# A change to a kernel

A Trainium2 kernel in raw Bass. Each change is traced through the code before it is run; then its result is given, and at the end why.

## The inputs

From the reference program:

~~~python
kernel_name = 'mk_conv_attn_hybrid_d2_conv_nchw384_r4_2e5aeb'
~~~

The reference program's inputs, by name, type and shape:

~~~text
x: float32 [32, 96, 32, 32]
L0_conv_qkv_w: float32 [96, 288]
L0_conv_proj_w: float32 [96, 96]
L0_conv_proj_b: float32 [96]
L0_conv_ln_g: float32 [96]
L0_conv_ln_b: float32 [96]
L0_conv_fc1_w: float32 [96, 384]
L0_conv_fc1_b: float32 [384]
L0_conv_fc2_w: float32 [384, 96]
L0_conv_fc2_b: float32 [96]
L1_attn_Wk: float32 [96, 96]
L1_attn_Wq: float32 [96, 96]
L1_attn_Wv: float32 [96, 96]
L1_attn_Wp: float32 [96, 96]
L1_attn_bp: float32 [96]
L1_ffn_W1: float32 [384, 96]
L1_ffn_b1: float32 [384]
L1_ffn_W2: float32 [96, 384]
L1_ffn_b2: float32 [96]
~~~

## The kernel

This version passes the check below. Parts that the changes do not touch are left out, as marked.

~~~python
import concourse.bass as bass
from concourse import mybir
from contextlib import ExitStack
import math
FP32 = mybir.dt.float32
BF16 = mybir.dt.bfloat16
U32 = mybir.dt.uint32
ALU = mybir.AluOpType
ACT = mybir.ActivationFunctionType
AX = mybir.AxisListType
BATCH, C, SIDE = 32, 96, 32
L = SIDE * SIDE
P = 128
TILES = L // P
BANK = 512
HIDDEN = 4 * C
CHUNKS = HIDDEN // P
# ... lines 18 to 24 left out
STACK = 6 * HD
GROUPS = 5
GB = BATCH // GROUPS
QB, QEPS = 128.0, 1e-5
NEG = -1.0e30
def _bcast(ap, axis, n):
    ap = ap.unsqueeze(axis)
    shape = list(ap.shape)
    shape[axis] = n
# ... lines 34 to 37 left out
def _constants(nc, ctx):
    def sb(name, shape, dt=FP32):
        return ctx.enter_context(nc.sbuf_tensor(name, shape, dt))
# ... lines 41 to 59 left out
    w["w2"] = sb("w2", [P, CHUNKS, C])
    w["b2"] = sb("b2", [C, 1])
    w["eps"] = sb("eps", [P, 1])
    return w
def prepare(nc, w, A):
    ctx = ExitStack()
    with ctx:
        def sb(name, shape, dt=FP32):
            return ctx.enter_context(nc.sbuf_tensor(name, shape, dt))
        def sem(name):
            return ctx.enter_context(nc.semaphore(name))
# ... lines 71 to 96 left out
        bank = [ctx.enter_context(nc.psum_tensor(f"prep{i}", [P, BANK], FP32)) for i in range(8)]
# ... lines 98 to 122 left out
        with nc.Block() as block:
# ... lines 124 to 207 left out
                    link(dve.tensor_tensor(w["w2"][:, :, c2], z2[:, :, c2], n2[:, :, c2], ALU.subtract))
            @block.tensor
            def _(pe):
# ... lines 211 to 222 left out
                for k in range(CHUNKS):
                    mm = pe.transpose(bank[7][:, k * C:(k + 1) * C], w2_raw[:, k * P:(k + 1) * P], idn[0:C, 0:C])
# ... lines 225 to 231 left out
def _pipeline(eng, body, items, stages, unroll):
    first = -(-(stages + 2) // unroll) * unroll
# ... lines 234 to 246 left out
def conv_block(nc, w, x_in, x1, rows):
    with ExitStack() as ctx:
        def sb(name, shape, dt=FP32):
            return ctx.enter_context(nc.sbuf_tensor("cb_" + name, shape, dt))
        def sem(name):
            return ctx.enter_context(nc.semaphore("cb_" + name))
        X = sb("x", [C, 2, L])
        XR = sb("x_again", [C, 2, L])
        X1 = sb("x1", [C, 2, L])
        XS = sb("xs", [C, 2, L])
# ... lines 257 to 260 left out
        QKV = sb("qkv", [P, 2, TILES, 4 * C])
# ... lines 262 to 268 left out
        KH = sb("k_hat", [P, 2, TILES, C])
        XN = sb("xn", [P, 2, TILES, C])
# ... lines 271 to 276 left out
        OH = sb("o_hat", [P, TILES, C])
        AM = sb("attn_matrix", [C, C])
        MM = sb("query_matrix", [C, C])
        XNT = sb("xn_t", [C, L])
        OHT = sb("o_hat_t", [C, L])
# ... lines 282 to 292 left out
        pq, pt, pf, po = (ctx.enter_context(nc.psum_tensor("cb_ps_" + n, [P, 2 * BANK], FP32))
                          for n in ("qkv", "turn", "hidden", "out"))
        KV, M_, G_ = po[0:C, 0:C], po[0:C, C:2 * C], po[0:C, 2 * C:2 * C + 3]
# ... lines 296 to 304 left out
        S = {n: sem(n) for n in names}
        def halves(ps):
            return ps[:, :].rearrange("p (a n) -> p a n", a=2)[:, :, 0:4 * C]
        with nc.Block() as block:
            @block.sync
            def _(sp):
                def body(i, r, lap, on):
                    if on(0):
                        _above(sp.wait_ge, S["xs_ready"], i - 1)
                        sp.dma_start(X[:, r, :], x_in[i]).then_inc(x_loaded[r], 16)
                    if on(3):
                        _above(sp.wait_ge, S["x1_ready"], i - 4)
                        sp.dma_start(XR[:, (r + 1) % 2, :], x_in[i - 3]).then_inc(xr_loaded[(r + 1) % 2], 16)
                    if on(4):
                        sp.wait_ge(S["x1_ready"], i - 3)
                        sp.dma_start(x1[i - 4], X1[:, r, :]).then_inc(x1_stored[r], 16)
                    if on(7):
                        sp.wait_ge(S["low_ready"], i - 6)
                        sp.dma_start(rows[i - 7].rearrange("(t p) n -> p t n", p=P),
                                     PK[:, (r + 1) % 2, :, :].rearrange("p (t j) n -> p t (j n)", j=HEADS)
                                     ).then_inc(rows_stored[(r + 1) % 2], 16)
# ... lines 326 to 330 left out
            def _(dve):
                def body(i, r, lap, on):
# ... lines 333 to 336 left out
                    if on(0):
                        dve.wait_ge(x_loaded[r], _dmas(lap, r, 0, 2))
                        for a in range(2):
                            dve.bn_stats(STATS[:, a, :], X[:, r, a * BANK:(a + 1) * BANK]).then_inc(S["bn_parts"], 1)
                        dve.wait_ge(S["bn_parts"], 2 * i + 2)
                        _above(dve.wait_ge, S["g_done"], i)
                    if on(2):
                        dve.wait_ge(S["kv_done"], i - 1)
                        dve.tensor_tensor(AM[:, :], KV, w["head_blocks"][:, :], ALU.mult).then_inc(S["a_ready"], 1)
                    if on(0):
                        dve.bn_aggr(MV[:, 0:2], STATS[:, :, :]).then_inc(S["bn_done"], 1)
                        dve.wait_ge(S["bn_done"], i + 1)
                        dve.scalar_tensor_tensor(out=MV[:, 2:3], in0=MV[:, 0:1], scalar=MV[:, 0:1], in1=MV[:, 1:2],
                                                 op0=ALU.mult, op1=ALU.add).then_inc(S["mv_ready"], 1)
                    if on(3):
                        dve.wait_ge(S["o_squares"], i - 2)
                        dve.tensor_reduce(OS[:, :], OSQ[:, :, :].rearrange("p t (h d) -> p (t h) d", d=LIN_DIM),
                                          AX.X, ALU.add).then_inc(S["o_sums"], 1)
# ... lines 355 to 357 left out
                    if on(0):
# ... lines 359 to 361 left out
                        dve.scalar_tensor_tensor(out=GV[:, 0:1], in0=GS[:, 0:1], scalar=GS[:, 0:1], in1=GS[:, 2:3],
                                                 op0=ALU.mult, op1=ALU.subtract).then_inc(S["gn_var"], 1)
# ... lines 364 to 366 left out
                    if on(5):
# ... lines 368 to 372 left out
                        dve.tensor_tensor(AQK[:, :, :, :].rearrange("p (t j) s d -> p t (j s d)", j=HEADS),
                                          AQKV[:, q, :, 0:2 * C], _bcast(ASC[:, q, :], 2, 2 * C),
                                          ALU.mult).then_inc(S["qk_ready"], 1)
# ... lines 376 to 379 left out
                    if on(1):
                        dve.wait_ge(S["squares"], 2 * i)
                        dve.tensor_reduce(VS[:, :], SQ[:, :, 2 * C:3 * C], AX.X, ALU.add)
                        dve.tensor_reduce(NS[:, :, :],
                                          SQ[:, :, 0:2 * C].rearrange("p t (h d) -> p t h d", d=LIN_DIM),
                                          AX.X, ALU.add).then_inc(S["norm_sums"], 1)
# ... lines 386 to 389 left out
                        dve.tensor_tensor(XN[:, q, :, :], QKV[:, q, :, 3 * C:4 * C], _bcast(XRS[:, :], 2, C),
                                          ALU.mult).then_inc(S["xn_ready"], 1)
                        dve.tensor_tensor(KH[:, q, :, :].rearrange("p t (h d) -> p t h d", d=LIN_DIM),
                                          QKV[:, q, :, C:2 * C].rearrange("p t (h d) -> p t h d", d=LIN_DIM),
                                          _bcast(KR[:, :, :], 3, LIN_DIM), ALU.mult).then_inc(S["khat_ready"], 1)
                    if on(3):
# ... lines 396 to 399 left out
                        dve.scalar_tensor_tensor(out=X1[:, q, :], in0=po[0:C, :], scalar=w["out_bias"][:, 0:1],
                                                 in1=XR[:, q, :], op0=ALU.add, op1=ALU.add).then_inc(S["x1_ready"], 1)
                    if on(2):
# ... lines 403 to 405 left out
                        dve.scalar_tensor_tensor(out=O[:, :, :].rearrange("p (a t) c -> p a (t c)", a=2),
                                                 in0=QV[:, r, :, :].rearrange("p (a t) c -> p a (t c)", a=2),
                                                 scalar=0.5, in1=halves(pf), op0=ALU.mult,
                                                 op1=ALU.add).then_inc(S["o_ready"], 1)
                    if on(0):
# ... lines 411 to 414 left out
                        dve.tensor_scalar(XS[:, r, :], X[:, r, :], GS[:, 0:1], GV[:, 2:3], ALU.subtract,
                                          ALU.mult).then_inc(S["xs_ready"], 1)
                _pipeline(dve, body, BATCH, 7, 2)
            @block.gpsimd
            def _(pool):
                def body(i, r, lap, on):
                    q = (r + 1) % 2
                    if on(3):
                        pool.wait_ge(S["o_scale"], i - 2)
                        _above(pool.wait_ge, S["oht_psum"], i - 3)
                        pool.tensor_tensor(OH[:, :, :].rearrange("p t (h d) -> p (t h) d", d=LIN_DIM),
                                           O[:, :, :].rearrange("p t (h d) -> p (t h) d", d=LIN_DIM),
                                           _bcast(OI[:, :], 2, LIN_DIM), ALU.mult).then_inc(S["ohat_ready"], 1)
                    if on(5):
                        pool.wait_ge(S["a_scale"], i - 4)
                        _above(pool.wait_ge, rows_stored[q], _dmas(lap, r, 7, 2))
                        v = PK[:, q, :, PW:PW + HD].bitcast(FP32).rearrange("p (t j) d -> p t j d", j=HEADS)
                        pool.tensor_tensor(v, AQKV[:, q, :, 2 * C:3 * C].rearrange("p t (j d) -> p t j d", d=HD),
                                           _bcast(_bcast(ASC[:, q, :], 2, HEADS), 3, HD),
                                           ALU.mult).then_inc(S["v_ready"], 1)
                        pool.wait_ge(S["high_ready"], i - 4)
                        _above(pool.wait_ge, S["low_ready"], i - 5)
                        pool.tensor_tensor(AR1[:, :, :, :], AQK[:, :, :, :], part(q, 0),
                                           ALU.subtract).then_inc(S["rest_ready"], 1)
                    if on(1):
                        pool.wait_ge(S["norm_roots"], 2 * i)
                        pool.tensor_tensor(QV[:, q, :, :].rearrange("p t (h d) -> p t h d", d=LIN_DIM),
                                           QKV[:, q, :, 2 * C:3 * C].rearrange("p t (h d) -> p t h d", d=LIN_DIM),
                                           _bcast(NR[:, q, :, 0:8], 3, LIN_DIM), ALU.mult).then_inc(S["qv_ready"], 1)
                _pipeline(pool, body, BATCH, 7, 2)
            @block.scalar
            def _(act):
                def body(i, r, lap, on):
# ... lines 448 to 484 left out
                    if on(1):
                        act.wait_ge(S["norm_sums"], i)
                        act.activation(VR[:, :], VS[:, :], ACT.Sqrt, bias=w["eps"][:, 0:1],
                                       scale=1.0 / C).then_inc(S["norm_roots"], 1)
                        act.activation(NR[:, q, :, :], NS[:, :, :], ACT.Sqrt).then_inc(S["norm_roots"], 1)
                    if on(2):
                        for k in range(CHUNKS):
                            for a in range(2):
                                act.wait_ge(S["fc1_psum"], 6 * (i - 2) + 2 * k + a + 1)
                                act.activation(HT[:, r, k, a * BANK:(a + 1) * BANK], pf[:, a * BANK:(a + 1) * BANK],
                                               ACT.Silu, bias=w["fc1_bias"][:, k:k + 1]).then_inc(S["hid_ready"], 1)
                    if on(4):
                        for t in range(TILES):
# ... lines 498 to 501 left out
                            act.activation(AQKV[:, r, t, :], pq[:, (t % 2) * BANK:(t % 2) * BANK + 3 * C], ACT.Copy)
                            act.activation(ASQ[:, t, :], pq[:, (t % 2) * BANK + 3 * C:(t % 2) * BANK + 4 * C],
                                           ACT.Square).then_inc(S["a_copied"], 1)
                _pipeline(act, body, BATCH, 7, 2)
            @block.tensor
            def _(pe):
                def hidden(i, k):
                    for a in range(2):
                        if k:
                            pe.wait_ge(S["hid_ready"], 6 * (i - 2) + 2 * k + a - 1)
                        pe.matmul(pf[:, a * BANK:(a + 1) * BANK], w["fc1"][:, k * P:(k + 1) * P],
                                  XNT[:, a * BANK:(a + 1) * BANK], start=True, stop=True).then_inc(S["fc1_psum"], 1)
                def body(i, r, lap, on):
                    q = (r + 1) % 2
                    if on(2):
                        pe.wait_ge(S["xn_ready"], i - 1)
                        _above(pe.wait_ge, S["oht_ready"], i - 3)
                        for t in range(TILES):
                            mm = pe.transpose(pt[0:C, t * P:(t + 1) * P], XN[:, r, t, :], w["ident"][:, :])
                        mm.then_inc(S["xnt_psum"], 1)
# ... lines 522 to 524 left out
                    if on(2):
                        for t in range(TILES):
                            mm = pe.matmul(KV, KH[:, r, t, :], QKV[:, r, t, 2 * C:3 * C], start=(t == 0),
                                           stop=(t == TILES - 1))
                        mm.then_inc(S["kv_done"], 1)
# ... lines 530 to 533 left out
                    if on(1):
                        pe.wait_ge(S["xs_ready"], i)
                        for t in range(TILES):
                            if t >= 2:
                                pe.wait_ge(S["qkv_copied"], 8 * (i - 1) + t - 1)
                            elif on(5):
                                pe.wait_ge(S["a_copied"], 8 * (i - 5) + t + 7)
                            elif on(2):
                                pe.wait_ge(S["qkv_copied"], 8 * (i - 1) + t - 1)
                            pe.matmul(pq[:, (t % 2) * BANK:(t % 2) * BANK + 4 * C], XS[:, q, t * P:(t + 1) * P],
# ... lines 544 to 548 left out
                    if on(3):
# ... lines 550 to 552 left out
                        for t in range(TILES):
                            mm = pe.transpose(pt[0:C, t * P:(t + 1) * P], OH[:, t, :], w["ident"][:, :])
                        mm.then_inc(S["oht_psum"], 1)
# ... lines 556 to 559 left out
                    if on(3):
                        if on(2):
                            pe.wait_ge(S["m_ready"], i - 1)
                        for a in range(2):
                            half = slice(a * BANK, (a + 1) * BANK)
                            for k in range(CHUNKS):
                                pe.matmul(po[0:C, half], w["fc2"][:, k, :], HT[:, q, k, half], start=(k == 0),
# ... lines 567 to 569 left out
                            mm = pe.matmul(po[0:C, half], w["proj"][:, :], OHT[:, half], start=False, stop=True)
                        mm.then_inc(S["out_done"], 1)
# ... lines 572 to 574 left out
                    if on(4):
                        for t in range(TILES):
                            if t >= 2:
                                pe.wait_ge(S["a_copied"], 8 * (i - 4) + t - 1)
                            elif on(1):
                                pe.wait_ge(S["qkv_copied"], 8 * (i - 1) + t + 7)
                            elif on(5):
                                pe.wait_ge(S["a_copied"], 8 * (i - 5) + t + 7)
                            pe.matmul(pq[:, (t % 2) * BANK:(t % 2) * BANK + 4 * C], X1[:, r, t * P:(t + 1) * P],
                                      w["w_attn"][:, :], start=True, stop=True).then_inc(S["a_psum"], 1)
                    if on(2):
                        pe.wait_ge(S["m_ready"], i - 1)
                        pe.wait_ge(S["hid_ready"], 6 * (i - 1))
                        for t in range(TILES):
                            c0 = (t // 4) * BANK + (t % 4) * C
                            mm = pe.matmul(pf[:, c0:c0 + C], XS[:, r, t * P:(t + 1) * P], MM[:, :], start=True,
                                           stop=True)
                        mm.then_inc(S["u_done"], 1)
                _pipeline(pe, body, BATCH, 7, 2)
def _score_units():
    units = [[(0, 0, BANK, 0)], [(0, BANK, BANK, 0)]]
    for kb in range(1, TILES // 2 + 1):
        q0 = kb * P
        units.append([(kb, q0, BANK, 0)])
        rest = L - q0 - BANK
        if rest:
            other = TILES - kb
            units.append([(kb, q0 + BANK, rest, 0), (other, other * P, kb * P, rest)])
    return units
def causal_attention(nc, w, rows, att):
    scale = C ** -0.5
    UNITS = _score_units()
    NU = len(UNITS)
    QUNITS = [(qb, k0, min(BANK, (qb + 1) * P - k0)) for qb in range(TILES)
              for k0 in range(0, (qb + 1) * P, BANK)]
    NQ = len(QUNITS)
    SLOTS = 4
    RING = 3
    QBANKS, KBANKS = 3, 2
    LAG = 2
    VW = 32
    QG = P // VW
    with ExitStack() as ctx:
        def sb(name, shape, dt=FP32):
            return ctx.enter_context(nc.sbuf_tensor("at_" + name, shape, dt))
        def pb(name, shape, dt=FP32):
            return ctx.enter_context(nc.psum_tensor("at_ps_" + name, shape, dt))
        def sem(name):
            return ctx.enter_context(nc.semaphore("at_" + name))
        ST = sb("stacks", [P, SLOTS, TILES, PW + PACK + PW], U32)
        V = sb("v", [P, SLOTS, TILES, VW])
        QT = sb("q_t", [P, SLOTS, L], BF16)
        KT = sb("k_t", [P, SLOTS, L], BF16)
        MX = sb("unit_max", [P, TILES, 2])
        NM = sb("neg_max", [P, TILES])
        MP = sb("max_parts", [P, TILES, 32], BF16)
        PR = sb("probs", [P, RING, BANK])
        RC = sb("recip", [P, TILES])
        ONE = sb("one", [P, 1, 1])
        OT = sb("out_t", [P, 2 * P])
        AT = sb("att", [P, SLOTS, TILES, HD])
        pq = pb("queries", [P, QBANKS, BANK])
        pk = pb("keys", [P, KBANKS, BANK])
        pv = pb("values", [P, BANK])
        turned = pb("turn", [P, L], BF16)
        po = pb("out", [P, BANK])
# ... lines 641 to 643 left out
        stored = [sem(f"stored{i}") for i in range(SLOTS)]
        names = ("set_up zeros_set one_set max_set parts_set spread q_turned k_turned q_ready k_ready q_scores unit_max head_max "
                 "max_high max_parts max_turned max_ready k_scores probs values out_copied out_turned recip out_ready").split()
        S = {n: sem(n) for n in names}
# ... lines 648 to 653 left out
        with nc.Block() as block:
            @block.sync
            def _(sp):
                def body(i, r, lap, on):
                    if on(0):
                        _above(sp.wait_ge, S["k_turned"], i - SLOTS + 1)
                        _above(sp.wait_ge, S["spread"], i - SLOTS + 1)
                        sp.dma_start(ST[:, r, :, PW:PW + PACK], src[i]).then_inc(loaded[r], 16)
                    if on(5):
                        q = (r - 5) % SLOTS
                        sp.wait_ge(S["out_ready"], i - 4)
                        sp.dma_start(dst[i - 5], AT[:, q, :, :]).then_inc(stored[q], 16)
                _pipeline(sp, body, NHEADS, 6, SLOTS)
                for r in range(SLOTS):
                    sp.wait_ge(stored[r], 16 * (NHEADS // SLOTS))
            @block.gpsimd
            def _(pool):
# ... lines 671 to 675 left out
                def body(i, r, lap, on):
                    if on(0):
                        pool.wait_ge(loaded[r], _dmas(lap, r, 0, SLOTS))
                        _above(pool.wait_ge, S["values"], NU * (i - SLOTS + 1))
                        v = ST[:, r, :, 2 * PW:2 * PW + HD].bitcast(FP32)
                        pool.tensor_tensor(V[:, r, :, 0:HD], v, ONE[:, :, :].broadcast_to([P, TILES, HD]), ALU.mult)
                        ks, qs = k_stack(r), q_stack(r)
                        pool.tensor_copy(ks[:, :, 0:2 * HD], ks[:, :, 3 * HD:5 * HD])
                        pool.tensor_copy(ks[:, :, 2 * HD:3 * HD], ks[:, :, 3 * HD:4 * HD])
                        pool.tensor_copy(qs[:, :, 3 * HD:4 * HD], qs[:, :, HD:2 * HD])
                        high = qs[:, :, 0:HD].rearrange("p t (m d) -> p t m d", m=1)
                        pool.tensor_copy(qs[:, :, 4 * HD:6 * HD].rearrange("p t (m d) -> p t m d", m=2),
                                         high.broadcast_to([P, TILES, 2, HD])).then_inc(S["spread"], 1)
                _pipeline(pool, body, NHEADS, 5, SLOTS)
            @block.tensor
            def _(pe):
                pe.wait_ge(S["set_up"], 2)
                def turn_q(i, r):
                    pe.wait_ge(S["spread"], i + 1)
                    _above(pe.wait_ge, S["max_ready"], i - 1)
                    for t in range(TILES):
                        mm = pe.transpose(turned[0:STACK, t * P:(t + 1) * P], q_stack(r)[:, t, :], w["ident_bf"][:, :])
                    mm.then_inc(S["q_turned"], 1)
                def turn_k(i, r):
                    pe.wait_ge(S["q_ready"], i + 1)
                    for t in range(TILES):
                        mm = pe.transpose(turned[0:STACK, t * P:(t + 1) * P], k_stack(r)[:, t, :], w["ident_bf"][:, :])
                    mm.then_inc(S["k_turned"], 1)
                def turn_max(h, last):
# ... lines 705 to 707 left out
                    for t in range(TILES):
                        mm = pe.transpose(turned[96:128, t * P:(t + 1) * P], MP[:, t, :], w["ident_bf"][:, :])
                    mm.then_inc(S["max_turned"], 1)
                def turn_out(h):
                    pe.wait_ge(S["out_copied"], h + 1)
                    _above(pe.wait_ge, S["out_ready"], h)
                    for a in range(2):
                        mm = pe.transpose(po[:, a * P:(a + 1) * P], OT[:, a * P:(a + 1) * P], w["ident"][:, :])
                    mm.then_inc(S["out_turned"], 1)
                def query_scores(h, slot, u):
# ... lines 718 to 723 left out
                    mm = pe.matmul(pq[:, u % QBANKS, 0:n], QT[0:STACK, slot, qb * P:(qb + 1) * P],
                                   KT[0:STACK, slot, k0:k0 + n], start=True, stop=True)
                    if diag:
                        mm = pe.matmul(pq[:, u % QBANKS, n - P:n], w["ident_bf"][:, :], w["mask_queries"][:, :],
                                       start=False, stop=True, skip_group_check=True)
                    mm.then_inc(S["q_scores"], 1)
                def key_scores(h, slot, u):
# ... lines 731 to 733 left out
                    for kb, q0, n, c0 in UNITS[u]:
                        diag = q0 == kb * P
                        mm = pe.matmul(pk[:, (slot * NU + u) % KBANKS, c0:c0 + n], KT[:, slot, kb * P:(kb + 1) * P],
                                       QT[:, slot, q0:q0 + n], start=True, stop=True)
                        if diag:
                            mm = pe.matmul(pk[:, (slot * NU + u) % KBANKS, c0:c0 + P], w["ident_bf"][:, :], w["mask_keys"][:, :],
                                           start=False, stop=True, skip_group_check=True)
                    mm.then_inc(S["k_scores"], 1)
                def values(h, slot, u):
# ... lines 743 to 745 left out
                    for kb, q0, n, c0 in UNITS[u]:
                        for b in range(n // P):
                            qb = q0 // P + b
                            row, col = VW * (qb % QG), P * (qb // QG)
                            mm = pe.matmul(out_t[row:row + VW, col:col + P], V[:, slot, kb, :],
                                           PR[:, u % RING, c0 + b * P:c0 + (b + 1) * P],
                                           start=(u == 0 and b < QG), stop=True, skip_group_check=True)
                    mm.then_inc(S["values"], 1)
                def body(i, r, lap, on):
                    nq = 0
                    for u in range(NU):
                        if u == 1 and on(3):
                            turn_max(i - 3, not on(2))
                        if on(2):
                            want = -(-NQ * (u + 1) // NU)
                            while nq < want:
                                query_scores(i - 2, (r - 2) % SLOTS, nq)
                                nq += 1
                        back = 3 if u >= LAG else 4
                        if on(back):
                            key_scores(i - back, (r - back) % SLOTS, (u - LAG) % NU)
                        back = 3 if u >= 2 * LAG else 4
                        if on(back):
                            values(i - back, (r - back) % SLOTS, (u - 2 * LAG) % NU)
                        if u == 3 and on(1):
                            turn_q(i - 1, (r - 1) % SLOTS)
                        if u == 5 and on(4):
                            turn_out(i - 4)
                        if u == 6 and on(1):
                            turn_k(i - 1, (r - 1) % SLOTS)
                _pipeline(pe, body, NHEADS, 5, SLOTS)
            @block.scalar
            def _(act):
                def body(i, r, lap, on):
                    q = (r - 1) % SLOTS
                    for u in range(NU):
                        back = 3 if u >= LAG else 4
                        if on(back):
                            v = (u - LAG) % NU
                            act.wait_ge(S["k_scores"], NU * (i - back) + v + 1)
                            _above(act.wait_ge, S["values"], NU * (i - back) + v - RING + 1)
                            act.activation(PR[:, v % RING, :], pk[:, ((r - back) % SLOTS * NU + v) % KBANKS, :], ACT.Exp,
                                           scale=scale).then_inc(S["probs"], 1)
                        if u == 3 and on(1):
                            act.wait_ge(S["q_turned"], i)
                            act.activation(QT[0:STACK, q, :], turned[0:STACK, :], ACT.Copy).then_inc(S["q_ready"], 1)
                        if u == 6 and on(1):
                            act.wait_ge(S["k_turned"], i)
                            act.activation(KT[0:STACK, q, :], turned[0:STACK, :], ACT.Copy).then_inc(S["k_ready"], 1)
                _pipeline(act, body, NHEADS, 5, SLOTS)
            @block.vector
            def _(dve):
# ... lines 798 to 804 left out
                def body(i, r, lap, on):
                    for u, (qb, k0, n) in enumerate(QUNITS):
                        if on(2):
                            dve.wait_ge(S["q_scores"], NQ * (i - 2) + u + 1)
                            dve.tensor_reduce(MX[:, qb, k0 // BANK:k0 // BANK + 1], pq[:, u % QBANKS, 0:n], AX.X,
                                              ALU.max).then_inc(S["unit_max"], 1)
                        if u == 1 and on(3):
                            dve.wait_ge(S["max_turned"], i - 2)
                            dve.tensor_copy(QT[96:128, (r - 3) % SLOTS, :], turned[96:128, :]
                                            ).then_inc(S["max_ready"], 1)
                        if u == 6 and on(4):
                            dve.wait_ge(S["values"], NU * (i - 3))
                            dve.tensor_copy(OT[:, :], out_t).then_inc(S["out_copied"], 1)
                        if u == 9 and on(4):
                            dve.wait_ge(S["out_turned"], i - 3)
                            dve.reciprocal(RC[:, :], out_ps[:, :, HD]).then_inc(S["recip"], 1)
                            dve.wait_ge(S["recip"], i - 3)
                            _above(dve.wait_ge, stored[r], _dmas(lap, r, 8, SLOTS))
                            dve.tensor_tensor(AT[:, r, :, :], out_ps[:, :, 0:HD], _bcast(RC[:, :], 2, HD),
                                              ALU.mult).then_inc(S["out_ready"], 1)
                    if on(2):
                        dve.wait_ge(S["unit_max"], NQ * (i - 1))
                        dve.tensor_reduce(NM[:, :], MX[:, :, :], AX.X, ALU.max, negate=True).then_inc(S["head_max"], 1)
                        dve.wait_ge(S["head_max"], i - 1)
                        _above(dve.wait_ge, S["max_turned"], i - 2)
                        dve.tensor_copy(MP[:, :, 0], NM[:, :]).then_inc(S["max_high"], 1)
                        dve.wait_ge(S["max_high"], i - 1)
                        dve.tensor_tensor(MP[:, :, 1], NM[:, :], MP[:, :, 0],
                                          ALU.subtract).then_inc(S["max_parts"], 1)
                _pipeline(dve, body, NHEADS, 5, SLOTS)
def project_and_ffn(nc, w, att, x1, y_out):
    LIMIT = QB - QEPS
    REST = BATCH - GROUPS * GB
    with ExitStack() as ctx:
        def sb(name, shape, dt=FP32):
            return ctx.enter_context(nc.sbuf_tensor("ff_" + name, shape, dt))
        def sem(name):
            return ctx.enter_context(nc.semaphore("ff_" + name))
        AR = sb("att_rows", [P, 2, TILES, C])
        X1 = sb("x1", [C, 2, L])
        AT = sb("att_t", [C, L])
        X2 = sb("x2", [C, GB, L])
        SQ = sb("squares", [P, TILES, C])
        VS = sb("var_sums", [P, TILES])
        VR = sb("var_roots", [P, TILES])
        SCALE = sb("scale", [P, TILES])
        XN = sb("xn", [P, 2, TILES, C])
        XNT = sb("xn_t", [C + 1, L])
# ... lines 853 to 859 stand in the diff
                          for n in ("turn", "out", "centred", "hidden"))
        xc = pc[:, :].rearrange("p (a n) -> p a n", a=2)[:, :, 0:4 * C]
        a_loaded = [sem(f"att_loaded{i}") for i in range(2)]
        x_loaded = [sem(f"x1_loaded{i}") for i in range(2)]
        stored = [sem(f"stored{i}") for i in range(2)]
        names = ("ones_set att_turned att_copied y_done x2_ready xc_done squares var_sums var_roots scale xn_ready "
                 "xn_turned xnt_ready y1_psum y1_copied y1_max max1 all_max1 scale1 gelu h_ready y2_psum y2_ready "
# ... lines 867 to 875 stand in the diff
                def load(j, entry):
# ... lines 877 to 899 stand in the diff
            def _(pe):
                pe.wait_ge(S["ones_set"], 2)
                def body(g, n, size):
                    full = size == GB
                    def hidden(j, k):
                        for a in range(2):
                            if k or j:
                                pe.wait_ge(S["y1_copied"], 6 * n(j) + 2 * k + a - 1)
# ... lines 908 to 918 stand in the diff
                    for j in range(size + 2):
                        if full and j >= 2:
                            pe.wait_ge(S["xn_ready"], n(j - 1))
                            for t in range(TILES):
                                mm = pe.transpose(pt[0:C, t * P:(t + 1) * P], XN[:, j % 2, t, :], w["ident"][:, :])
                            mm.then_inc(S["xn_turned"], 1)
                        if full and 1 <= j <= size:
                            pe.wait_ge(S["x2_ready"], n(j))
                            for t in range(TILES):
                                c0 = (t // 4) * BANK + (t % 4) * C
                                mm = pe.matmul(pc[:, c0:c0 + C], X2[:, j - 1, t * P:(t + 1) * P], w["centre"][:, :],
                                               start=True, stop=True)
                            mm.then_inc(S["xc_done"], 1)
                        if j < size:
                            pe.wait_ge(a_loaded[j % 2], (g * (GB // 2) + (j // 2 + 1)) * 16)
                            if full and j >= 2:
                                pe.wait_ge(S["xnt_ready"], n(j - 1))
# ... lines 936 to 969 stand in the diff
                def body(g, n, size):
                    full = size == GB
                    for j in range(size + 2):
                        if full and j >= 2:
                            act.wait_ge(S["xn_turned"], n(j - 1))
                            act.activation(XNT[0:C, :], pt[0:C, :], ACT.Copy).then_inc(S["xnt_ready"], 1)
                        if j < size:
                            act.wait_ge(S["att_turned"], n(j + 1))
                            act.activation(AT[:, :], pt[0:C, :], ACT.Copy).then_inc(S["att_copied"], 1)
                        if full and 1 <= j <= size:
                            act.wait_ge(S["xc_done"], n(j))
                            act.activation(SQ[:, :, :].rearrange("p (a t) c -> p a (t c)", a=2), xc,
                                           ACT.Square).then_inc(S["squares"], 1)
                            act.wait_ge(S["var_sums"], n(j))
                            act.activation(VR[:, :], VS[:, :], ACT.Sqrt, bias=w["eps"][:, 0:1],
                                           scale=1.0 / C).then_inc(S["var_roots"], 1)
                        if full and j >= 2:
                            for k in range(CHUNKS):
                                for a in range(2):
                                    act.wait_ge(S["y1_psum"], 6 * n(j - 2) + 2 * k + a + 1)
                                    act.activation(Y1[:, j - 2, k, a * BANK:(a + 1) * BANK],
                                                   pf[:, a * BANK:(a + 1) * BANK], ACT.Copy
                                                   ).then_inc(S["y1_copied"], 1)
                    if full:
                        act.wait_ge(S["scale1"], 2 * g + 2)
                        for j in range(size + 1):
                            if j < size:
                                for k in range(CHUNKS):
                                    act.activation(Y1[:, j, k, :], Y1[:, j, k, :], ACT.Gelu,
# ... lines 999 to 1005 stand in the diff
            def _(dve):
                dve.memset(ROW[:, :], 1.0).then_inc(S["ones_set"], 1)
                dve.memset(XNT[C:C + 1, :], 1.0).then_inc(S["ones_set"], 1)
                def group_scale(g, entry, peak, maxima, M, name, all_name, scale_name):
                    dve.wait_ge(S[peak], entry)
                    dve.tensor_reduce(M[:, 0:1], maxima[:, :], AX.X, ALU.max).then_inc(S[name], 1)
                    dve.wait_ge(S[all_name], 2 * g + 1)
                    dve.tensor_reduce(M[0:1, 1:2], pc[0:1, 0:M.shape[0]], AX.X, ALU.max).then_inc(S[name], 1)
                    dve.wait_ge(S[all_name], 2 * g + 2)
                    dve.tensor_scalar(M[:, 2:3], pc[0:M.shape[0], BANK:BANK + 1], QEPS, 1.0 / QB, ALU.add, ALU.mult
                                      ).then_inc(S[scale_name], 1)
                    dve.wait_ge(S[scale_name], 2 * g + 1)
                    dve.reciprocal(M[:, 3:4], M[:, 2:3]).then_inc(S[scale_name], 1)
# ... lines 1019 to 1028 stand in the diff
                            dve.tensor_reduce(VS[:, :], SQ[:, :, :], AX.X, ALU.add).then_inc(S["var_sums"], 1)
                            dve.wait_ge(S["var_roots"], n(j))
                            dve.reciprocal(SCALE[:, :], VR[:, :]).then_inc(S["scale"], 1)
                            dve.wait_ge(S["scale"], n(j))
                            for a in range(2):
                                ins = dve.tensor_tensor(XN[:, q, 4 * a:4 * a + 4, :],
                                                        xc[:, a, :].rearrange("p (t c) -> p t c", c=C),
                                                        _bcast(SCALE[:, 4 * a:4 * a + 4], 2, C), ALU.mult)
                            ins.then_inc(S["xn_ready"], 1)
                        if j < size:
                            dve.wait_ge(S["y_done"], n(j + 1))
                            dve.wait_ge(x_loaded[j % 2], (g * (GB // 2) + (j // 2 + 1)) * 16)
                            dve.scalar_tensor_tensor(out=X2[:, j, :], in0=py[0:C, :], scalar=w["bp"][:, 0:1],
                                                     in1=X1[:, j % 2, :], op0=ALU.add, op1=ALU.add
                                                     ).then_inc(S["x2_ready"], 1)
                        if full and j >= 2:
# ... lines 1045 to 1051 stand in the diff
                                dve.wait_ge(S["gelu"], 3 * n(j) + k + 1)
                                dve.tensor_scalar(Y1[:, j, k, :], Y1[:, j, k, :], LIMIT, None, ALU.min
                                                  ).then_inc(S["h_ready"], 1)
                        if j:
# ... lines 1056 to 1072 stand in the diff
    rows = nc.dram_tensor("qkv_rows", [BATCH, L, HEADS * PACK], U32, kind="Internal").ap()
    att = nc.dram_tensor("attention_rows", [BATCH, L, C], FP32, kind="Internal").ap()
    x_in = A["x"].rearrange("b c h w -> b c (h w)")
    y_out = out.rearrange("b c h w -> b c (h w)")
    with ExitStack() as ctx:
        w = _constants(nc, ctx)
        prepare(nc, w, A)
        conv_block(nc, w, x_in, x1, rows)
        causal_attention(nc, w, rows, att)
        project_and_ffn(nc, w, att, x1, y_out)
_INS = ['x', 'L0_conv_qkv_w', 'L0_conv_proj_w', 'L0_conv_proj_b', 'L0_conv_ln_g', 'L0_conv_ln_b',
        'L0_conv_fc1_w', 'L0_conv_fc1_b', 'L0_conv_fc2_w', 'L0_conv_fc2_b', 'L1_attn_Wk', 'L1_attn_Wq',
        'L1_attn_Wv', 'L1_attn_Wp', 'L1_attn_bp', 'L1_ffn_W1', 'L1_ffn_b1', 'L1_ffn_W2', 'L1_ffn_b2']
def kernel(**inputs):
# ... lines 1087 to 1092 left out
    for name in _INS:
        a = _np.ascontiguousarray(inputs[name])
        arrays[f"in_{name}_dram"] = a
        args[name] = nc.dram_tensor(f"in_{name}_dram", a.shape, _mybir.dt.from_np(a.dtype), kind="ExternalInput").ap()
# ... lines 1097 to 1101 left out
~~~

## The check

Each version is built for the chip and then run in the instruction-level simulator with its race detector on. The run must end, and the outputs must be finite and agree with the reference within bounds. A version can fail by a data race, a semaphore race, a deadlock, NaN or inf, wrong values, a read of memory that it has not written, or a refusal by the build. The simulator fills memory that was never written with NaN and refuses most reads of bytes that still belong to an earlier tile.

## Change 1, to the kernel above

~~~diff
--- before.py
+++ after.py
@@ -853,7 +853,7 @@
         Y1 = sb("hidden", [P, GB, CHUNKS, L])
         Y2 = sb("ffn", [C, GB, L])
         OUT = sb("out", [C, 2, L])
-        G1, G2 = sb("max1", [P, GB]), sb("max2", [C, GB])
+        G1, G2 = sb("max1", [P, GB * CHUNKS]), sb("max2", [C, GB])
         ROW = sb("row_of_ones", [1, P])
         M1, M2 = sb("group_max1", [P, 4]), sb("group_max2", [C, 4])
         pt, py, pc, pf = (ctx.enter_context(nc.psum_tensor("ff_ps_" + n, [P, 2 * BANK], FP32))
@@ -867,9 +867,12 @@
                  "y2_max max2 all_max2 scale2 limited out_ready").split()
         S = {n: sem(n) for n in names}
         def groups(eng, body):
-            with eng.Fori(0, GROUPS) as g:
+            body(0, lambda j: j, GB)
+            with eng.Fori(1, GROUPS) as g:
                 body(g, lambda j: g * GB + j, GB)
             body(GROUPS, lambda j: GROUPS * GB + j, REST)
+        def first(g):
+            return isinstance(g, int) and g == 0
         with nc.Block() as block:
             @block.sync
             def _(sp):
@@ -877,23 +880,22 @@
                     sp.dma_start(AR[:, j % 2, :, :], att[entry].rearrange("(t p) c -> p t c", p=P)
                                  ).then_inc(a_loaded[j % 2], 16)
                     sp.dma_start(X1[:, j % 2, :], x1[entry]).then_inc(x_loaded[j % 2], 16)
+                def body(g, n, size):
+                    for j in range(GB):
+                        if not first(g):
+                            sp.wait_ge(S["out_ready"], n(j + 1) - GB)
+                            sp.dma_start(y_out[n(j) - GB], OUT[:, j % 2, :]).then_inc(stored[j % 2], 16)
+                        if size == GB:
+                            sp.wait_ge(S["att_turned"], n(j + 1))
+                            sp.wait_ge(S["x2_ready"], n(j + 1))
+                            load(j, n(j + 2))
+                    if size == REST:
+                        for j in range(REST):
+                            sp.wait_ge(S["x2_ready"], n(j + 1))
+                            sp.dma_start(y_out[n(j)], X2[:, j, :]).then_inc(stored[j % 2], 16)
                 load(0, 0)
                 load(1, 1)
-                with sp.Fori(0, GROUPS) as g:
-                    n = g * GB
-                    for j in range(2, GB):
-                        sp.wait_ge(S["att_turned"], n + (j - 1))
-                        sp.wait_ge(S["x2_ready"], n + (j - 1))
-                        load(j, n + j)
-                    for j in range(GB):
-                        sp.wait_ge(S["out_ready"], n + (j + 1))
-                        sp.dma_start(y_out[n + j], OUT[:, j % 2, :]).then_inc(stored[j % 2], 16)
-                    for j in range(2):
-                        sp.wait_ge(stored[j], (g + 1) * (16 * GB // 2))
-                        load(j, n + (GB + j))
-                for j in range(REST):
-                    sp.wait_ge(S["x2_ready"], GROUPS * GB + j + 1)
-                    sp.dma_start(y_out[GROUPS * GB + j], X2[:, j, :]).then_inc(stored[j % 2], 16)
+                groups(sp, body)
                 for r in range(2):
                     sp.wait_ge(stored[r], 16 * (BATCH // 2))
             @block.tensor
@@ -908,11 +910,13 @@
                             pe.matmul(pf[:, a * BANK:(a + 1) * BANK], w["w1"][:, k * P:(k + 1) * P],
                                       XNT[:, a * BANK:(a + 1) * BANK], start=True, stop=True
                                       ).then_inc(S["y1_psum"], 1)
-                    def spread_max(M, name, all_name):
+                    def row_of_maxima(M, name, all_name, g):
                         parts = M.shape[0]
                         pe.wait_ge(S[name], 2 * g + 1)
                         pe.transpose(pc[0:1, 0:parts], M[:, 0:1], w["ident"][0:parts, 0:parts]
                                      ).then_inc(S[all_name], 1)
+                    def spread_max(M, name, all_name, g):
+                        parts = M.shape[0]
                         pe.wait_ge(S[name], 2 * g + 2)
                         pe.matmul(pc[0:parts, BANK:BANK + 1], ROW[:, 0:parts], M[0:1, 1:2], start=True, stop=True
                                   ).then_inc(S[all_name], 1)
@@ -936,34 +940,41 @@
                             for t in range(TILES):
                                 mm = pe.transpose(pt[0:C, t * P:(t + 1) * P], AR[:, j % 2, t, :], w["ident"][:, :])
                             mm.then_inc(S["att_turned"], 1)
+                        if j == 0 and not first(g):
+                            row_of_maxima(M2, "max2", "all_max2", g - 1)
                         if full and j >= 2:
                             pe.wait_ge(S["xnt_ready"], n(j - 1))
                             hidden(j - 2, 0)
                         if j < size:
                             pe.wait_ge(S["att_copied"], n(j + 1))
-                            if not full or j:
+                            if j:
                                 pe.wait_ge(S["x2_ready"], n(j))
+                            elif not first(g):
+                                pe.wait_ge(S["y2_ready"], n(0) - 1)
                             for a in range(2):
                                 half = slice(a * BANK, (a + 1) * BANK)
                                 mm = pe.matmul(py[0:C, half], w["wp"][:, :], AT[:, half], start=True, stop=True)
                             mm.then_inc(S["y_done"], 1)
+                        if j == 0 and not first(g):
+                            spread_max(M2, "max2", "all_max2", g - 1)
                         if full and j >= 2:
                             hidden(j - 2, 1)
                             hidden(j - 2, 2)
                     if not full:
                         return
-                    spread_max(M1, "max1", "all_max1")
+                    row_of_maxima(M1, "max1", "all_max1", g)
+                    spread_max(M1, "max1", "all_max1", g)
                     for j in range(size):
-                        pe.wait_ge(S["h_ready"], 3 * n(j + 1))
-                        if j:
-                            pe.wait_ge(S["y2_ready"], n(j))
-                        for a in range(2):
-                            half = slice(a * BANK, (a + 1) * BANK)
-                            for k in range(CHUNKS):
-                                mm = pe.matmul(py[0:C, half], w["w2"][:, k, :], Y1[:, j, k, half], start=(k == 0),
+                        if j >= 2:
+                            pe.wait_ge(S["y2_ready"], n(j - 1))
+                        banks = (py, pf)[j % 2]
+                        for k in range(CHUNKS):
+                            pe.wait_ge(S["h_ready"], 3 * n(j) + k + 1)
+                            for a in range(2):
+                                half = slice(a * BANK, (a + 1) * BANK)
+                                mm = pe.matmul(banks[0:C, half], w["w2"][:, k, :], Y1[:, j, k, half], start=(k == 0),
                                                stop=(k == CHUNKS - 1))
                         mm.then_inc(S["y2_psum"], 1)
-                    spread_max(M2, "max2", "all_max2")
                 groups(pe, body)
             @block.scalar
             def _(act):
@@ -999,7 +1010,7 @@
                                                    scale=M1[:, 3:4]).then_inc(S["gelu"], 1)
                             if j:
                                 act.wait_ge(S["y2_psum"], n(j))
-                                act.activation(Y2[:, j - 1, :], py[0:C, :], ACT.Identity, bias=w["b2"][:, 0:1]
+                                act.activation(Y2[:, j - 1, :], (py, pf)[(j - 1) % 2][0:C, :], ACT.Identity, bias=w["b2"][:, 0:1]
                                                ).then_inc(S["y2_ready"], 1)
                 groups(act, body)
             @block.vector
@@ -1019,10 +1030,25 @@
                 def body(g, n, size):
                     full = size == GB
                     def peak1(j):
-                        dve.wait_ge(S["y1_copied"], 6 * n(j + 1))
-                        dve.tensor_reduce(G1[:, j:j + 1], Y1[:, j, :, :], AX.XY, ALU.max,
-                                          apply_absolute_value=True).then_inc(S["y1_max"], 1)
-                    for j in range(size + 2):
+                        for k in range(CHUNKS):
+                            dve.wait_ge(S["y1_copied"], 6 * n(j) + 2 * k + 2)
+                            dve.tensor_reduce(G1[:, CHUNKS * j + k:CHUNKS * j + k + 1], Y1[:, j, k, :], AX.X,
+                                              ALU.max, apply_absolute_value=True).then_inc(S["y1_max"], 1)
+                    def output(j):
+                        dve.tensor_scalar(Y2[:, j, :], Y2[:, j, :], M2[:, 3:4], LIMIT, ALU.mult, ALU.min
+                                          ).then_inc(S["limited"], 1)
+                        dve.wait_ge(S["limited"], n(j + 1) - GB)
+                        if j >= 2:
+                            dve.wait_ge(stored[j % 2], (g * (GB // 2) + (j // 2 - GB // 2)) * 16)
+                        dve.scalar_tensor_tensor(out=OUT[:, j % 2, :], in0=Y2[:, j, :], scalar=-LIMIT,
+                                                 in1=X2[:, j, :], op0=ALU.max, op1=ALU.add
+                                                 ).then_inc(S["out_ready"], 1)
+                    if not first(g):
+                        group_scale(g - 1, n(0), "y2_max", G2, M2, "max2", "all_max2", "scale2")
+                        dve.wait_ge(S["scale2"], 2 * g)
+                    for j in range(max(size + 2, GB)):
+                        if not first(g) and j < GB:
+                            output(j)
                         if full and 1 <= j <= size:
                             q = (j - 1) % 2
                             dve.wait_ge(S["squares"], n(j))
@@ -1045,7 +1071,10 @@
                             peak1(j - 2)
                     if not full:
                         return
-                    group_scale(g, n(size), "y1_max", G1, M1, "max1", "all_max1", "scale1")
+                    if not first(g):
+                        for r in range(2):
+                            dve.wait_ge(stored[r], g * (16 * GB // 2))
+                    group_scale(g, 3 * n(size), "y1_max", G1, M1, "max1", "all_max1", "scale1")
                     for j in range(size + 1):
                         if j < size:
                             for k in range(CHUNKS):
@@ -1056,17 +1085,6 @@
                             dve.wait_ge(S["y2_ready"], n(j))
                             dve.tensor_reduce(G2[:, j - 1:j], Y2[:, j - 1, :], AX.X, ALU.max,
                                               apply_absolute_value=True).then_inc(S["y2_max"], 1)
-                    group_scale(g, n(size), "y2_max", G2, M2, "max2", "all_max2", "scale2")
-                    dve.wait_ge(S["scale2"], 2 * g + 2)
-                    for j in range(size):
-                        dve.tensor_scalar(Y2[:, j, :], Y2[:, j, :], M2[:, 3:4], LIMIT, ALU.mult, ALU.min
-                                          ).then_inc(S["limited"], 1)
-                        dve.wait_ge(S["limited"], n(j + 1))
-                        if j >= 2:
-                            dve.wait_ge(stored[j % 2], (g * (GB // 2) + j // 2) * 16)
-                        dve.scalar_tensor_tensor(out=OUT[:, j % 2, :], in0=Y2[:, j, :], scalar=-LIMIT,
-                                                 in1=X2[:, j, :], op0=ALU.max, op1=ALU.add
-                                                 ).then_inc(S["out_ready"], 1)
                 groups(dve, body)
 def build(nc, A, out):
     x1 = nc.dram_tensor("x_after_conv", [BATCH, C, L], FP32, kind="Internal").ap()
~~~

### Trace

1. Hunks, with GB = 32 // 5 = 6, REST = 2, CHUNKS = 3.
- `G1` grows to [P, 18].
- `groups` peels g = 0, loops g = 1..4, then runs the tail g = 5; `first(g)` is added.
- SP: stores of group g−1 move into group g's j loop, next to `load(j, n(j + 2))`. Touches `AR`, `X1`, `OUT`, `X2`, `stored`, `a_loaded`, `x_loaded`.
- PE: `spread_max` is split in two; both use `pc`.
- PE: the max2 steps move to j == 0 of the next group; the `py` wait at j == 0 becomes `y2_ready >= n(0) - 1`; the w2 matmuls alternate `py`/`pf` with per-chunk `h_ready` waits.
- ACT: the Y2 copy reads `(py, pf)[(j - 1) % 2]`.
- DVE: `peak1` runs per chunk; `output` and the max2 `group_scale` move to the next group.
- DVE: `stored` waits are added before the max1 `group_scale`, with entry `3 * n(size)`.
- DVE: the old output block is removed, with its `scale2`, `limited` and `stored` waits.

2. SP counts. The loads cover entries 0 and 1, then n(j+2) for g = 0..4, j = 0..5, which is 2..31. `load(j, ...)` refills slot j%2 after `att_turned` and `x2_ready >= n(j + 1)`, so entry n(j) has been consumed from both `AR` and `X1`. Each slot receives 16 loads; the tail wait (15 + 1)·16 = 256 matches. Stores: 15 per slot from g = 1..5 plus one tail store, 256 = 16·(32 // 2).

3. Deadlock? In group 1, SP at j waits `out_ready >= j + 1`. DVE's `output(j)` waits `stored[j % 2] >= (j // 2)·16`, the store SP issued at j−2. SP reaches that store after `x2_ready >= n(j - 2)`, raised by DVE at j−3. The max2 chain runs DVE reduce, PE transpose (`max2 >= 1`), DVE reduce, PE matmul (`max2 >= 2`). Between the two PE steps sits the `py` matmul, which needs `att_copied >= 7` and `y2_ready >= 5`, both from ACT without DVE work of group 1. The chain closes.

4. `py` reuse at j == 0, g = 1. The w2 items 0, 2, 4 use `py`; ACT's read of item 4 raises `y2_ready` to 5 = n(0) − 1. Covered. Inside the w2 loop, item j waits `y2_ready >= n(j - 1)`, the read of item j−2 in the same tensor. Item 1 writes `pf` after `max1 >= 2g + 1`, which follows `y1_max >= 3 n(6)` and hence every `y1_copied` read of `pf`. Item 0 writes `py` after the same chain, which follows DVE's last `x2_ready` read by semaphore waits. The two halves are separate banks, so the interleaved `start=(k == 0)` groups do not clear each other's bits.

5. `pf` at the next group's `hidden(0, 0)`, which skips the wait as `k or j` is false. ACT's read of item 5 raises `y2_ready` to 6; DVE waits for it, reduces, and `max2 >= 1` reaches PE at j == 0, before `hidden` at j == 2. Ordered.

6. `pc` sharing. At g = 1, j == 0, PE writes `pc[0:1, 0:96]` and `pc[0:96, BANK]`; DVE reads them with `tensor_reduce` (raises `max2` to 2) and `tensor_scalar` (raises `scale2`). At j == 1 PE overwrites `pc` with the centre matmuls after `x2_ready >= n(1)`. DVE raises that after `wait_ge(S["scale2"], 2 * g)`, so both reads have completed. Earlier `xc` readers finished before the max1 steps of group 0, which wrote `pc` too.

7. `X2` reuse. `output(j)` reads `X2[:, j, :]` in the instruction that raises `out_ready`. In the same j trip DVE later writes `out=X2[:, j, :]` after waits on `y_done` and `x_loaded` only. Does anything tie the write to the completion of the read? At j = 0, g = 1: `y_done >= 7` comes from PE after `att_copied` and `y2_ready`, none of which follows `out_ready`. The two instructions are adjacent on DVE: read of `X2[:, 0]`, then write of it, with no semaphore. This is write after read on one engine. The Trainium skill, "PSUM — Partial Sum Buffer", states that the VectorE queue is strict FIFO. The Trainium skill, "VectorE: DVE Perf Modes", warns of same-engine read after write only. A later in-order instruction writes after the earlier one has streamed its input, so this pair is a weak suspicion and not an established fault.

8. `Y2`. `output(j)` scales `Y2[:, j]` in place, waits `limited >= n(j + 1) - GB` (j + 1 at g = 1, the matching count), then reads it. The first read follows ACT's write through `y2_ready`. ACT rewrites `Y2[:, j − 1]` in group g after `scale1 >= 2g + 2`. DVE raises that after the new waits `stored[r] >= g·48`, which imply all six `out_ready` increments through SP's waits. Closed by those lines. `M2[:, 3:4]` is read after `scale2 >= 2g`, the reciprocal's increment.

9. `OUT` reuse. For j ≥ 2 the wait covers the store of j−2: g = 1, j = 2 gives (3 + 1 − 3)·16 = 16; g = 5, j = 5 gives (15 + 2 − 3)·16 = 224, the 14th store of slot 1, item 27, which precedes item 29. For j = 0, 1 at g ≥ 2, the wait `stored[r] >= (g − 1)·48` in the previous group covers the slot's last store. Each store is issued after an `out_ready` that follows the previous store's completion, so one DMA is in flight per semaphore in these groups.

10. The tail, g = 5. The j loop runs `max(4, 6)` = 6 trips, so six outputs run. SP issues stores of items 24..29, then waits `x2_ready >= 31` and issues `y_out[30]` from `X2[:, 0]` on `stored[0]`. `x2_ready` reached 31 at DVE's trip j = 0. Is item 28's store on `stored[0]` complete at that moment? SP waits only on `out_ready >= 30`; that increment follows `stored[1] >= 224` and, from j = 4, `stored[0] >= 224`, which is item 26. Item 28's store (224 → 240) can be in flight with item 30's (→ 256). The waits on `stored[0]` are 224, already passed before item 28 was issued, and the final 256, which needs both in full. No wait sits at 240, so no wait can be met by mixed increments. The old code waited `stored[j]` before this point; that wait is gone, but the two DMAs touch different bytes.

11. Tail `X2` and `py`. `X2[:, 0]` is written at trip 0 and stored after `x2_ready >= 31`; no later write follows. PE j = 1 waits `x2_ready >= 31` before rewriting `py`.

12. `G1`. Eighteen columns are written per group, `y1_max` reaches 18(g + 1) = `3 * n(size)`. `peak1` chunk k waits 6n(j) + 2k + 2, both halves. `AX.X` over [128, 1024] gives [128, 1]. Growth is 48 bytes. `y2_max >= n(0)` equals 6g. `G2` is rewritten in group g after the `scale2` waits. `h_ready >= 3 n(j) + k + 1` matches DVE's per-chunk increment. At g = 0 all wait values are positive integers.

13. `pt` at j == 0 and 1: the preceding wait lines are unchanged, and `AT` reuse is ordered through `att_turned` as before. The lines defining the DVE wait before `G1`'s next write are the `scale1` chain; its reduce completes before `max1` increments.

14. Weighing. Counts agree, no cycle appears, and the cross-engine reuses close on quoted waits. The riskiest new accesses are ACT's rewrite of `Y2`, closed by `dve.wait_ge(stored[r], g * (16 * GB // 2))`, and the same-engine rewrite of `X2[:, j]`, which rests on DVE's queue order. The forecast is a pass, with a data race on `X2` as the residual risk.

Verdict before the run: it passes the check (chance of passing: 66 in 100).

### Result

The version failed with a data race.

~~~text
RaceCondition: Single-core race (core 0)
WRITE(ff_x2) without proper synchronization with prior op READ(ff_x2) which is DVE instruction #4559, but this WRITE is only synchronized with DVE instructions through #4558.
Prior Instruction I-8594 : DVE TensorScalarPtr wait:S[ff_limited]>=R[DVE_tmp_8591] out=[dt.float32@ff_out_set:[[2048, 96], [1, 1024]]] in=[dt.float32@ff_ffn_set:[[6144, 96], [1, 1024]], -127.99999, dt.float32@ff_x2_set:[[6144, 96], [1, 1024]]] op0=AluOpType.max reverse0=False op1=AluOpType.add reverse1=False apply_transpose=False is_tensor_scalar_addr=False is_scalar_tensor_tensor=True is_tensor_tensor_scan=False negate_second_output=False  update:S[ff_out_ready]++1
Current Instruction I-8605 : DVE TensorScalarPtr wait:S[ff_x1_loaded0]>=R[DVE_tmp_8602] out=[dt.float32@ff_x2_set:[[6144, 96], [1, 1024]]] in=[dt.float32@ff_ps_out_set:[[1024, 96], [1, 1024]], dt.float32@bp_set:[[1, 96], [1, 1]], dt.float32@ff_x1_set:[[2048, 96], [1, 1024]]] op0=AluOpType.add reverse0=False op1=AluOpType.add reverse1=False apply_transpose=False is_tensor_scalar_addr=False is_scalar_tensor_tensor=True is_tensor_tensor_scan=False negate_second_output=False  update:S[ff_x2_ready]++1
~~~

## Trying a fix

Step 7 named this pair. Prior #4559 (I-8594) is `output(j)` reading `X2`, raising `ff_out_ready`; the current I-8605 rewrites `ff_x2`, synchronized only through #4558. The new `output(j)` call set it off; the write needs `out_ready >= n(j + 1) - GB`.

~~~diff
--- before.py
+++ after.py
@@ -1063,4 +1063,6 @@
                             ins.then_inc(S["xn_ready"], 1)
                         if j < size:
+                            if not first(g):
+                                dve.wait_ge(S["out_ready"], n(j + 1) - GB)
                             dve.wait_ge(S["y_done"], n(j + 1))
                             dve.wait_ge(x_loaded[j % 2], (g * (GB // 2) + (j // 2 + 1)) * 16)
~~~

At g = 1, j = 0 the wait asks for 1, and in the tail at j = 1 for 26: exactly the increment of the `output(j)` just issued, so the read of `X2[:, j]` has completed before its rewrite. That increment stands earlier on the same engine and needs nothing behind the wait, so no cycle appears. The other reuses of `Y2`, `OUT`, `pc` and `M2` close on quoted waits; a second hidden race is the remaining risk. Chance of passing: 88 in 100.

The patched version passed the check.

The patched version passed, which confirms the wait on `out_ready` in the simulator; it was not run on a chip. The patch cures the fault: 7 − 6 = 1 and 32 − 6 = 26 are the reader's own increments. It gives up only the overlap of that read with the write of the same `X2[:, j]`, and keeps the rest of the change. No other place to mend shows in the printed lines.

## Why change 1 failed

The message shows that DVE program order does not order a read and a later write; a wait chain from the completion of the read, or of a later instruction on the same engine, or an explicit drain must. Before the change SP loaded the next group's first two `X1` entries only after the `out_ready` waits and `sp.wait_ge(stored[j], (g + 1) * (16 * GB // 2))`, so `x_loaded` carried that order.

Chip harm is unsettled: the Trainium skill, "VectorE: DVE Perf Modes", measures same-engine read after write, yet says an instruction that is not held can start before earlier ones finish.

The trace in hindsight. Step 7 found the pair and the missing semaphore, then rated it "a weak suspicion", which step 14 kept only as a residual risk. Its ground was "A later in-order instruction writes after the earlier one has streamed its input". The page on DRAIN has the next op wait until the pipe empties, but adds that a next op that is not held starts earlier. A strict FIFO queue gives issue order, not completion, and a measured hazard for read after write does not make write after read safe.

The printed diff showed that a guard had gone. Step 10 noticed the removal ("that wait is gone, but the two DMAs touch different bytes") and tested it only against the stores, not as the link from `out_ready` through `x_loaded` to the `X2` write. Step 8 credited the new `stored[r]` waits with ordering `Y2`; nothing similar stood before the `X2` write.

For j ≥ 1 in full groups, `dve.wait_ge(S["scale"], n(j))` stands between the read and the write, and the reciprocal that it waits for comes after the read on DVE, so "after waits on `y_done` and `x_loaded` only" in step 7 is wrong for those trips. Step 11 checked the tail's `X2` write against the store only; tail trips j = 0 and 1 hold the same unordered pair (not run alone), and the wait in the patched version covers them. The counts in steps 2, 3, 9, 10 and 12 recount correctly.

To carry over. When a change moves a reader next to the instruction that rewrites its buffer on VectorE, look for a wait chain to the write from the completion of the reader, or of a later instruction on the same engine; this checker does not accept queue order alone. For each removed wait, follow what it ordered indirectly through later semaphores.
